# A change to a kernel

A Trainium2 kernel in Tile. Each change is traced through the code before it is run; then its result is given, and at the end why.

## The inputs

From the reference program:

~~~python
kernel_name = 'mk_flamingo_gated_d4_seqx_r4_1f1cdb'
~~~

The reference program's inputs, by name, type and shape:

~~~text
x: float32 [1, 2048, 256]
ctx_1024: float32 [1, 1601, 256]
mask_BxS2_if0: int32 [1, 1601]
mask_BxSxS2_bf0: bool [1, 2048, 1601]
mask_BxS2_bf0: bool [1, 1601]
g_xattn: float32 [4]
g_ffn: float32 [4]
L0_xattn_Wk: float32 [256, 256]
L0_xattn_bk: float32 [256]
L0_xattn_Wv: float32 [256, 256]
L0_xattn_bv: float32 [256]
L0_xattn_Wq: float32 [256, 256]
L0_xattn_bq: float32 [256]
L0_xattn_Woff: float32 [80, 256]
L0_xattn_boff: float32 [80]
L0_xattn_Wo: float32 [256, 256]
L0_xattn_bo: float32 [256]
L0_ffn_w1: float32 [1024, 256]
L0_ffn_conv_w: float32 [1024, 1, 3]
L0_ffn_conv_b: float32 [1024]
L0_ffn_w2: float32 [256, 1024]
L1_xattn_Wq: float32 [256, 256]
L1_xattn_bq: float32 [256]
L1_xattn_Wk: float32 [256, 256]
L1_xattn_bk: float32 [256]
L1_xattn_Wv: float32 [256, 256]
L1_xattn_bv: float32 [256]
L1_xattn_Wo: float32 [256, 256]
L1_xattn_bo: float32 [256]
L1_ffn_w_gate: float32 [1024, 256]
L1_ffn_w_up: float32 [1024, 256]
L1_ffn_w_down: float32 [256, 1024]
L2_xattn_Wq: float32 [256, 256]
L2_xattn_Wk: float32 [256, 256]
L2_xattn_Wv: float32 [256, 256]
L2_xattn_Wo: float32 [256, 256]
L2_ffn_shared_w1: float32 [1024, 256]
L2_ffn_shared_b1: float32 [1024]
L2_ffn_shared_w2: float32 [256, 1024]
L2_ffn_shared_b2: float32 [256]
L2_ffn_router_w: float32 [8, 256]
L2_ffn_router_b: float32 [8]
L2_ffn_spec_w1: float32 [8, 1024, 256]
L2_ffn_spec_b1: float32 [8, 1024]
L2_ffn_spec_w2: float32 [8, 256, 1024]
L2_ffn_spec_b2: float32 [8, 256]
L3_xattn_Wq: float32 [256, 256]
L3_xattn_Wkv: float32 [256, 512]
L3_xattn_Wout: float32 [256, 256]
L3_xattn_bout: float32 [256]
L3_ffn_router_w: float32 [8, 256]
L3_ffn_w1: float32 [8, 1024, 256]
L3_ffn_b1: float32 [8, 1024]
L3_ffn_w2: float32 [8, 256, 1024]
L3_ffn_b2: float32 [8, 256]
~~~

## The kernel

This version passes the check below. Parts that the changes do not touch are left out, as marked.

~~~python
from contextlib import ExitStack
import concourse.bass as bass
import concourse.tile as tile
from concourse import mybir
from concourse.masks import make_causal_mask, make_identity
from concourse._compat import with_exitstack
F32 = mybir.dt.float32
F32R = mybir.dt.float32r
F16 = mybir.dt.float16
BF16 = mybir.dt.bfloat16
I32 = mybir.dt.int32
U32 = mybir.dt.uint32
# ... lines 13 to 15 left out
AX = mybir.AxisListType
P = 128
S = 2048
S2 = 1601
D = 256
H = 16
HD = 16
NK = 5
HK = H * NK
FF = 1024
NE = 8
NC = S // P
EPS = 1e-5
NEG = -1e30
MAGIC = 12582912.0
VW = 17
VT = 4 * VW + 16
SW = (S2 + 3) // 4
TROWS = S2 + 3
# ... lines 35 to 40 stand in the diff
    const = ctx.enter_context(tc.tile_pool(name="const", bufs=1))
    res = ctx.enter_context(tc.tile_pool(name="res", bufs=1))
    sm = ctx.enter_context(tc.tile_pool(name="sm", bufs=2))
    psum = ctx.enter_context(tc.tile_pool(name="psum", bufs=2, space=bass.MemoryType.PSUM))
    dram = ctx.enter_context(tc.tile_pool(name="dram", bufs=1, space=bass.MemoryType.DRAM))
    def ps_two(name):
        return psum.tile([P, 2, 512], F32, tag="mx", name=name)
    def ps_st(name):
        return psum.tile([P, 512], F32, tag="st", name=name)
    def ps_acc(name):
        return psum.tile([P, 512], F32, tag="ac", name=name, bufs=1)
    def ps_one(name):
        return psum.tile([P, 512], F32, tag="ms", name=name, bufs=1)
    def row(pool, ap, n, name, tag=None):
        t = pool.tile([P, n], ap.dtype, tag=tag or name, name=name)
        nc.sync.dma_start(t, ap.partition_broadcast(P))
        return t
    def load(pool, ap, name, tag=None, bufs=None):
        t = pool.tile(list(ap.shape), ap.dtype, tag=tag or name, name=name, bufs=bufs)
        nc.sync.dma_start(t, ap)
        return t
    x = res.tile([P, NC, D], F32, tag="x", name="x")
    for c in range(NC - 1, -1, -4):
# ... lines 64 to 67 left out
    diag = const.tile([P, 3 * P], F32, tag="diag", name="diag")
    nc.gpsimd.memset(diag, 0.0)
    nc.gpsimd.affine_select(
        out=diag, in_=diag, compare_op=ALU.not_equal, fill=1.0, base=P - 1,
        pattern=[[-1, 3 * P]], channel_multiplier=1,
    )
    ident = diag[:, P - 1 : 2 * P - 1]
    down1 = diag[:, P - 2 : 2 * P - 2]
    down1_in = diag[:, 2 * P - 2 : 3 * P - 2]
    up1 = diag[:, P : 2 * P]
    up1_in = diag[0:1, 0:P]
    ident_b = const.tile([P, P], BF16, tag="ident_b", name="ident_b")
    nc.vector.tensor_copy(ident_b, ident)
    cmask = const.tile([P, P], BF16, tag="cmask", name="cmask")
    make_causal_mask(nc, cmask, mask_val=NEG)
    cmaskT = const.tile([P, P], BF16, tag="cmaskT", name="cmaskT")
    nc.gpsimd.memset(cmaskT, 0.0)
    nc.gpsimd.affine_select(
# ... lines 86 to 91 stand in the diff
    nc.scalar.activation(gates, gates, AF.Tanh)
    def gate_x(i):
        return gates[:, i : i + 1]
    def gate_f(i):
        return gates[:, 4 + i : 5 + i]
    def add_gated(pool, c, o, gate, bias=None):
        if bias is not None:
            t = pool.tile([P, D], F32, tag="og", name=f"og_{c}", bufs=1)
            nc.vector.tensor_tensor(t, o, bias, ALU.add)
            o = t
        nc.vector.scalar_tensor_tensor(x[:, c, :], o, gate, x[:, c, :], ALU.mult, ALU.add)
    def rsqrt(out_, v, n, name):
        y = sm.tile([P, n], F32, tag=f"rsy{n}", name=f"rsy_{name}")
        t = sm.tile([P, n], F32, tag=f"rst{n}", name=f"rst_{name}")
        yi = y.bitcast(I32)
        nc.vector.tensor_scalar(yi, v.bitcast(I32), 1, None, ALU.logical_shift_right)
        nc.vector.tensor_scalar(yi, yi, -1.0, float(0x5F3759DF), ALU.mult, ALU.add)
        for k in range(3):
            nc.vector.scalar_tensor_tensor(t, y, -0.5, y, ALU.mult, ALU.mult)
            nc.vector.tensor_tensor(t, t, v, ALU.mult)
# ... lines 112 to 118 stand in the diff
            nc.vector.bn_stats(st, x[:, c0 + i, :])
            nc.vector.bn_aggr(mv[:, i, :], st)
        v = sm.tile([P, n], F32, tag=f"va{n}", name=f"va_{name}")
# ... lines 122 to 128 stand in the diff
                ALU.subtract, ALU.mult,
            )
        return xn
    def turned(xT, xn, n, name):
        for dd in range(2):
            pt = ps_one(f"lnT_{name}_{dd}")
            for i in range(n):
                nc.tensor.transpose(
                    pt[:, i * P : (i + 1) * P], xn[:, i, dd * P : (dd + 1) * P], ident
                )
            nc.scalar.copy(xT[:, dd, : n * P], pt[:, : n * P])
    def quantised(outs, ins, pool, name, width):
        n = len(ins)
        am = sm.tile([P, n, 2], F32, tag=f"am{n}", name=f"am_{name}")
        for i, t in enumerate(ins):
            nc.vector.tensor_reduce(
                am[:, i, 0:1], t, AX.X, ALU.max, apply_absolute_value=True
# ... lines 146 to 150 left out
        for i, (t, o) in enumerate(zip(ins, outs)):
            nc.vector.tensor_scalar(t, t, am[:, i, 1:2], MAGIC, ALU.mult, ALU.add)
            nc.vector.tensor_scalar(o, t, MAGIC, None, ALU.subtract)
        return am[:, :, 0]
    def ternary(out_, w, name, ones):
        ws = const.tile([P, 2], F32, tag=f"ws_{name}", name=f"ws_{name}")
        w = w.rearrange("p c n -> p (c n)")
        nc.vector.tensor_reduce(ws[:, 1:2], w, AX.X, ALU.add, apply_absolute_value=True)
        pt = ps_one(f"wsum_{name}")
        nc.tensor.matmul(pt[:, 0:1], ones, ws[:, 1:2], start=True, stop=True)
        nc.vector.tensor_scalar(
            ws[:, 0:1], pt[:, 0:1], 1.0 / (D * FF), 1e-5, ALU.mult, ALU.max
# ... lines 163 to 165 left out
        nc.vector.tensor_scalar(w, w, MAGIC, 1.0, ALU.subtract, ALU.min)
        nc.vector.tensor_scalar(
            out_.rearrange("p c n -> p (c n)"), w, -1.0, None, ALU.max
        )
        return ws[:, 0:1]
    def power(out_, m, e, name):
        o = out_.bitcast(I32)
        nc.vector.tensor_scalar(out_[:, 0:1], m, 1e-30, None, ALU.max)
        nc.vector.tensor_scalar(o[:, 0:1], o[:, 0:1], 0x7F800000, None, ALU.bitwise_and)
        nc.vector.tensor_scalar(
            o[:, 0:1], o[:, 0:1], -1.0, float((254 + e) << 23), ALU.mult, ALU.add
        )
        nc.vector.tensor_scalar(
            o[:, 1:2], o[:, 0:1], -1.0, float(254 << 23), ALU.mult, ALU.add
        )
    kd = {
        li: dram.tile([H, 64, K2 + (S if li == 3 else 0)], F32, tag=f"kd{li}", name=f"kd{li}")
        for li in (1, 2, 3)
    }
    md = dram.tile([S, K2], BF16, tag="md", name="md")
    w1d = dram.tile([P, 12, FF], F16, tag="w1d", name="w1d")
    w2d = dram.tile([P, 8, D], BF16, tag="w2d", name="w2d")
    wgd = dram.tile([P, 4, FF], BF16, tag="wgd", name="wgd")
    wdd = dram.tile([P, 8, D], BF16, tag="wdd", name="wdd")
    vd = {
        li: dram.tile(
            [4, P, NCK + (NC if li == 3 else 0), VT], F32, tag=f"vd{li}", name=f"vd{li}"
        )
        for li in (1, 2, 3)
    }
    blocks = [(t0, 512) for t0 in range(S - 512, -1, -512)]
    def aux_rows(pool):
        t = pool.tile([P, 8], F32, tag="auxc", name="auxc")
        ti = pool.tile([P, 2], I32, tag="auxi", name="auxi")
        nc.gpsimd.iota(ti[:, 0:1], pattern=[[0, 1]], base=0, channel_multiplier=1)
        nc.vector.tensor_scalar(ti[:, 1:2], ti[:, 0:1], 15, None, ALU.bitwise_and)
        nc.vector.tensor_scalar(ti[:, 0:1], ti[:, 0:1], 47, None, ALU.bitwise_and)
        nc.vector.tensor_copy(t[:, 0:2], ti)
        one, pad, tmp = t[:, 2:3], t[:, 3:4], t[:, 4:5]
        nc.vector.tensor_scalar(pad, t[:, 1:2], float(PADROW), None, ALU.is_equal)
        nc.vector.tensor_scalar(one, t[:, 0:1], 2.5, None, ALU.is_lt)
        lo = 32 + AUXB
        nc.vector.tensor_scalar(tmp, t[:, 0:1], lo - 0.5, None, ALU.is_gt)
        nc.vector.tensor_tensor(one, one, tmp, ALU.add)
        nc.vector.tensor_scalar(tmp, t[:, 0:1], lo + 2.5, None, ALU.is_gt)
        nc.vector.tensor_tensor(one, one, tmp, ALU.subtract)
        return one, pad
    def keys(pool, li, w, bias, src, s0, n_all, at, last=0):
        for ee in range(2):
            hi = pool.tile([P, n_all + last], F32R, tag="khi", name=f"khi{li}_{ee}_{at}")
            lo = pool.tile([P, n_all + last], F32R, tag="klo", name=f"klo{li}_{ee}_{at}")
            for n0 in range(0, n_all, 512):
                n = min(512, n_all - n0)
                pk = ps_st(f"pk{li}_{ee}_{at + n0}")
                for dd in range(2):
                    nc.tensor.matmul(
                        pk[:, :n], w[:, dd, ee * P : (ee + 1) * P],
                        src[:, dd, s0 + n0 : s0 + n0 + n], start=dd == 0, stop=dd == 1,
                    )
                h = hi[:, n0 : n0 + n]
                if bias is None:
                    nc.scalar.copy(h, pk[:, :n])
                    nc.vector.tensor_tensor(
                        lo[:, n0 : n0 + n], pk[:, :n], h.bitcast(F32), ALU.subtract
                    )
                else:
                    b = bias[:, ee : ee + 1]
                    nc.scalar.activation(h, pk[:, :n], AF.Identity, bias=b)
                    nc.vector.scalar_tensor_tensor(
                        lo[:, n0 : n0 + n], pk[:, :n], b, h.bitcast(F32), ALU.add, ALU.subtract
                    )
            for t in (hi, lo) if last else ():
                nc.vector.tensor_copy(
                    t[:, n_all:], t[:, n_all - 1 : n_all].bitcast(F32).to_broadcast([P, last])
# ... lines 240 to 245 left out
    def value_tiles(pool):
        ts = []
        for i in range(3):
# ... lines 249 to 253 left out
            ts.append(t)
        return ts
    def values(ts, li, w, bias, src, s0, n_all, ci0):
        for i in range((n_all + P - 1) // P):
            kp = min(P, n_all - i * P)
            pv = ps_st(f"pv{li}_{ci0 + i}")
            for dd in range(2):
                nc.tensor.matmul(
                    pv[:kp, :D], src[:, dd, s0 + i * P : s0 + i * P + kp], w[:, dd, :],
# ... lines 263 to 267 left out
            if bias is not None:
                nc.vector.tensor_tensor(
                    o4, i4, bias[:kp].rearrange("p (g j d) -> p g j d", g=4, d=HD), ALU.add
# ... lines 271 to 274 left out
    table = dram.tile([H * TROWS, 64], F32, tag="table", name="table")
    def gather_table(pool, cT):
        wk = load(pool, a["L0_wk"], "wk0", tag="wk")
        wv = load(pool, a["L0_wv"], "wv0", tag="wv")
        bk = row(pool, a["L0_bk"], D, "bk0")
        bv = row(pool, a["L0_bv"], D, "bv0")
# ... lines 281 to 287 left out
        for kc in range(NCK):
# ... lines 289 to 291 left out
            pt = ps_st(f"pkv_{kc}")
            for i, (w, bias) in enumerate(((wk, bk), (wv, bv))):
                for dd in range(2):
                    nc.tensor.matmul(
                        pt[:kp, i * D : (i + 1) * D], cT[:, dd, k0 : k0 + kp], w[:, dd, :],
                        start=dd == 0, stop=dd == 1,
                    )
                nc.vector.tensor_tensor(
                    kv[:kp, :, i * HD : (i + 1) * HD],
                    pt[:kp, i * D : (i + 1) * D].rearrange("p (h d) -> p h d", d=HD),
                    bias[:kp].rearrange("p (h d) -> p h d", d=HD),
# ... lines 303 to 306 left out
    def sampled_setup(s0, pool):
        w = {
            "wq": load(s0, a["L0_wq"], "wq0"),
            "woff": load(s0, a["L0_woff"], "woff0"),
            "wo": load(s0, a["L0_wo"], "wo0"),
            "bqp": load(s0, a["L0_bqp"], "bqp0"),
            "bq4": row(s0, a["L0_bq"], D, "bq0"),
            "boff": row(s0, a["L0_boff"], HK, "boff0"),
            "bo": row(s0, a["L0_bo"], D, "bo0"),
        }
        nc.vector.tensor_scalar(w["bq4"], w["bq4"], 0.25, None, ALU.mult)
        mi = pool.tile([P, S2], I32, tag="mi", name="mi")
# ... lines 319 to 321 left out
        ln = s0.tile([P, 4], F32, tag="ln", name="ln")
        L, rL, nL, nan = (ln[:, i : i + 1] for i in range(4))
        nc.vector.tensor_reduce(L, mf, AX.X, ALU.add)
        nc.vector.tensor_scalar(L, L, 1.0, None, ALU.subtract)
# ... lines 326 to 329 left out
        def counted(n, pattern, base, cm, name):
            ti = pool.tile([P, n], I32, tag="ti", name=f"{name}_i")
            view = ti if len(pattern) == 1 else ti.rearrange("p (h k) -> p h k", k=NK)
            nc.gpsimd.iota(view, pattern=pattern, base=base, channel_multiplier=cm)
            t = s0.tile([P, n], F32, tag=name, name=name)
            nc.vector.tensor_copy(t, ti)
# ... lines 336 to 344 left out
    def sampled_in(s2, w, c):
        xn = normed(s2, c, 1, f"s{c}")
        xT = s2.tile([P, 2, P], F32, tag="xT0", bufs=1, name=f"xT0_{c}")
        pt = ps_one(f"xT0p_{c}")
        for dd in range(2):
# ... lines 350 to 361 left out
        for dd in range(2):
# ... lines 363 to 365 left out
        for ee in range(2):
            nc.scalar.activation(
                qT[:, ee, :], pq[:, ee * P : (ee + 1) * P], AF.Identity,
                bias=w["bqp"][:, ee : ee + 1],
# ... lines 370 to 372 left out
        po = ps_one(f"poff_{c}")
# ... lines 374 to 383 left out
        f0 = s2.tile([P, HK], F32, tag="f0", name=f"f0_{c}", bufs=1)
        f1 = s2.tile([P, HK], F32, tag="f1", name=f"f1_{c}", bufs=1)
        L, rL, nL = w["L"], w["rL"], w["nL"]
# ... lines 387 to 406 left out
        for u in range(NU):
            g = s2.tile([P, ku, 64], F32, tag="g", name=f"g_{c}_{u}", bufs=NU + 1)
            for k in range(ku):
                nc.gpsimd.indirect_dma_start(
                    out=g[:, k, :], out_offset=None, in_=table[:, :],
                    in_offset=bass.IndirectOffsetOnAxis(
# ... lines 413 to 418 left out
    def sampled_out(s2, w, c, q4, ww, gs):
# ... lines 420 to 433 left out
        s1 = sm.tile([P, H, NK], F32, tag="s1", name=f"s1_{c}", bufs=2)
# ... lines 435 to 463 left out
        pt = ps_one(f"cxT_{c}")
        for dd in range(2):
# ... lines 466 to 470 left out
        po = ps_one(f"po0_{c}")
        for dd in range(2):
# ... lines 473 to 476 left out
    def conv_setup(f0, pool, ones):
        w1 = load(pool, a["L0_w1"], "L0w1", tag="fw", bufs=1)
        s1 = ternary(w1, w1, "l0w1", ones)
# ... lines 480 to 502 left out
        w2 = load(pool, a["L0_w2"], "L0w2", tag="fw", bufs=1)
# ... lines 504 to 508 left out
        cb = row(f0, a["conv_b"], FF, "cb")
# ... lines 510 to 523 left out
    def conv_in(fp, w, c):
        xn = normed(fp, c, 1, f"c{c}")
# ... lines 526 to 528 left out
        pt = ps_one(f"xqT_{c}")
        for dd in range(2):
# ... lines 531 to 534 left out
        p2 = pt[:, :D].rearrange("p (d n) -> p d n", d=2)
# ... lines 536 to 544 left out
    def conv_chunk(fp, w, c, w1c, w2q):
        sx = w["sx"]
        pt = ps_one(f"cs_{c}")
# ... lines 548 to 564 left out
        for t in range(3):
            ph = ps_two(f"cph_{c}_{t}")
# ... lines 567 to 583 left out
    def down(fp, c, q, w2, coef, name):
        hT = fp.tile([P, 8, P], BF16, tag="p", bufs=7, name=f"{name}hT_{c}")
        pt = ps_two(f"{name}pt_{c}")
# ... lines 587 to 592 left out
        po = ps_one(f"{name}po_{c}")
# ... lines 594 to 598 left out
        for n, dst in (("wg", wgd[:, 0:2, :]), ("wu", wgd[:, 2:4, :]), ("wd", wdd)):
# ... lines 600 to 610 left out
    def gated_chunk(fp, w, c, wg, wd):
        xn = normed(fp, c, 1, f"g{c}")
        q = fp.tile([P, D], BF16, tag="xqb", bufs=1, name=f"gqb_{c}")
        s = quantised([q], [xn[:, 0, :]], fp, f"gx{c}", D)
        pt = ps_one(f"gqT_{c}")
        for dd in range(2):
# ... lines 617 to 620 left out
        xT = fp.tile([P, 2, P], BF16, tag="xTg", bufs=1, name=f"xTg_{c}")
        nc.scalar.copy(xT.rearrange("p d n -> p (d n)"), pt[:, :D])
        h = fp.tile([P, FF], F32, tag="h", name=f"gh_{c}")
        for nh in range(2):
            p2 = ps_two(f"gp_{c}_{nh}")
# ... lines 626 to 639 left out
        nc.vector.tensor_reduce(m, h, AX.X, ALU.max, apply_absolute_value=True)
# ... lines 641 to 652 left out
    for i in range(1):
        mpad_.append(const.tile([P, 4, P], BF16, tag=f"mpad{i}", name=f"mpad{i}"))
# ... lines 655 to 672 left out
    def queries(bp, w, t0, n, qd):
        li = w["li"]
        xn = normed(bp, t0 // P, n // P, f"a{li}_{t0}", tag="h")
        xT = bp.tile([P, 2, n], F32, tag="h", name=f"xTa{li}_{t0}")
# ... lines 677 to 715 left out
    def scored(bp, w, t0, n, g, qd, masks):
        li, mode = w["li"], w["mode"]
        nm = f"{li}_{t0}_{g}"
# ... lines 719 to 727 left out
        for t in range(2):
            h2 = slice(4 * g + 2 * t, 4 * g + 2 * t + 2)
            kt.append(bp.tile([P, kd[li].shape[2]], F32R, tag="kt", name=f"kt{nm}_{t}", bufs=w["kbufs"]))
# ... lines 731 to 733 left out
            q.append(bp.tile([P, n], F32R, tag="q", name=f"q{nm}_{t}", bufs=4))
# ... lines 735 to 740 left out
        for t, i in [(t, i) for t in range(2) for i in range(ni)]:
# ... lines 742 to 766 left out
            for pi, k0 in enumerate(starts):
                ps = ps_two(f"ps{nm}_{i}_{t}_{pi}")
                m0, m1 = max(k0, d0), min(k0 + wd, d0 + P)
# ... lines 770 to 797 left out
        pt = ps_one(f"nm{nm}")
# ... lines 799 to 810 left out
    def weighed(bp, w, t0, n, g, masks, kt, v, q, todo):
        mode, nm, ni = w["mode"], f"{w['li']}_{t0}_{g}", n // P
        acc = ps_acc(f"acc{nm}")
        for m, (ci, k0, kp, at, diagonal) in enumerate(todo):
            ps_ = []
            for j in range(4):
                t, hh = divmod(j, 2)
# ... lines 818 to 834 left out
                p = bp.tile([P, 512], F32, tag="p", name=f"p{nm}_{ci}_{j}", bufs=7)
                nc.scalar.activation(p[:kp, at:n], st[:kp, at:n], AF.Exp)
                ps_.append(p)
            for j, p in enumerate(ps_):
                nc.tensor.matmul(
                    acc[32 * j : 32 * j + 32, at:n], v[:kp, ci, j * VW : j * VW + 32],
                    p[:kp, at:n], start=m == 0, stop=m == len(todo) - 1,
                )
        raw = bp.tile([P, n], F32, tag="raw", name=f"raw{nm}", bufs=1)
        nc.scalar.copy(raw, acc[:, :n])
        return raw
    def settled(bp, w, t0, n, g, raw, o):
        nm, ni = f"{w['li']}_{t0}_{g}", n // P
        tr = ps_one(f"tr{nm}")
        for i in range(ni):
            nc.tensor.transpose(tr[:, i * P : (i + 1) * P], raw[:, i * P : (i + 1) * P], ident)
        tr3 = tr[:, :n].rearrange("p (i e) -> p i e", e=32)
        rs = sm.tile([P, ni * 4], F32, tag="rs", name=f"rs{nm}")
        nc.vector.tensor_scalar(rs, tr3[:, :, HD], 1e-30, None, ALU.max)
        nc.vector.reciprocal(rs, rs)
        nc.vector.tensor_tensor(
            o[:, :, g * 64 : g * 64 + 64].rearrange("p i (j d) -> p i j d", d=HD),
            tr3[:, :, 0:HD].rearrange("p (i j) d -> p i j d", j=4),
            rs.rearrange("p (i j) -> p i j", j=4).unsqueeze(3).to_broadcast([P, ni, 4, HD]),
            ALU.mult,
        )
    def project(bp, w, t0, n, o):
        li = w["li"]
        for i in range(n // P):
            c = t0 // P + i
            pt = ps_one(f"oT{li}_{c}")
            for dd in range(2):
                nc.tensor.transpose(
                    pt[:, dd * P : (dd + 1) * P], o[:, i, dd * P : (dd + 1) * P], ident
                )
            oT = bp.tile([P, 2, P], F32, tag="oT", name=f"oTs{li}_{c}", bufs=1)
            nc.scalar.copy(oT.rearrange("p c n -> p (c n)"), pt[:, :D])
            po = ps_one(f"po{li}_{c}")
            for dd in range(2):
                nc.tensor.matmul(
                    po[:, :D], oT[:, dd, :], w["wo"][:, dd, :], start=dd == 0, stop=dd == 1
                )
            add_gated(bp, c, po[:, :D], gate_x(li), w["bo"])
    def attend(bp, units, finish):
        before = None
        for unit in units + [None]:
            now = None
            if unit is not None:
                now = scored(bp, *unit())
            if before is not None:
                finish(before, weighed(bp, *before))
            before = now
    class Inflow:
        PACE = 84.0
        def __init__(self, pool, w):
            self.pool, self.w = pool, w
            self.c, self.now, self.due = NC, 0.0, 0.0
            self.ahead = sampled_in(pool, w, NC - 1)
# ... lines 893 to 905 left out
    def first_part():
# ... lines 907 to 910 left out
        with ExitStack() as st:
            s0 = st.enter_context(tc.tile_pool(name="s0", bufs=1))
            s2 = st.enter_context(tc.tile_pool(name="s2", bufs=2))
            f0 = st.enter_context(tc.tile_pool(name="f0", bufs=1))
            ap_ = st.enter_context(tc.tile_pool(name="ap", bufs=1))
            EARLY = 4
            with tc.tile_pool(name="pro", bufs=1) as pro:
                cT = pro.tile([P, 2, S2], F32, tag="cT", name="cT")
                nc.sync.dma_start(cT, a["ctxT"].rearrange("(c p) k -> p c k", p=P))
                sw = sampled_setup(s0, pro)
# ... lines 921 to 924 left out
                one, pad = aux_rows(const)
                aux = pro.tile([P, K2], F32R, tag="aux", name="aux")
                kpr = row(pro, a["kpm"], SW, "kpr").bitcast(U8)
                npad = const.tile([P, 1], F32, tag="npad", name="npad")
# ... lines 929 to 931 left out
                cw = conv_setup(f0, pro, ones)
# ... lines 933 to 935 left out
                for li in (1, 2, 3):
                    if li == 1:
# ... lines 938 to 940 left out
                        nc.vector.tensor_scalar(
                            aux[:, S2:], kpr[:, S2 - 1 : S2].to_broadcast([P, K2 - S2]),
# ... lines 943 to 952 left out
                    if li == 3:
                        for n0 in range(0, S, 512):
# ... lines 955 to 959 left out
                    wk = load(pro, a[f"L{li}_wk"], f"L{li}wk", tag="wk")
                    wv = load(pro, a[f"L{li}_wv"], f"L{li}wv", tag="wv")
                    kb = vb = None
                    if li == 1:
                        kb = load(pro, a["L1_bk"], "L1bk")
                        vb = row(pro, a["L1_bv"], D, "L1bv")
                    keys(pro, li, wk, kb, cT, 0, S2, 0, K2 - S2)
# ... lines 967 to 969 left out
                gw = gated_setup(f0, pro, ones)
# ... lines 971 to 979 left out
            bp = st.enter_context(tc.tile_pool(name="bp", bufs=2))
            fp = st.enter_context(tc.tile_pool(name="fp", bufs=1))
            done_in = NC
            for t0, n in blocks:
                c0, c1 = t0 // P, (t0 + n) // P
                for c in range(done_in - 1, max(c0 - 2, -1), -1):
                    inflow.need(c)
                    conv_in(fp, cw, c)
                done_in = max(c0 - 1, 0)
                w1c = load(fp, w1d, f"w1c_{t0}", tag="fwa")
                w2q = load(fp, w2d, f"w2q_{t0}", tag="fwb")
                for c in range(c1 - 1, c0 - 1, -1):
# ... lines 992 to 994 left out
                for li in (1, 2):
# ... lines 996 to 1009 left out
                    if li == 1:
                        wg = load(fp, wgd, f"wg_{t0}", tag="fwa")
                        wd = load(fp, wdd, f"wd_{t0}", tag="fwb")
                        for c in range(c0, c1):
# ... lines 1014 to 1016 left out
    def third_attention(qds):
        with ExitStack() as st:
            ap_ = st.enter_context(tc.tile_pool(name="ap3", bufs=1))
            bp = st.enter_context(tc.tile_pool(name="bp3", bufs=2))
            w = attention_setup(ap_, 3)
            w["kbufs"] = 4
            wk = load(ap_, a["L3_wk"], "L3wk_", tag="wk")
            wv = load(ap_, a["L3_wv"], "L3wv_", tag="wv")
            vts = value_tiles(ap_)
            os_ = {}
            def unit(t0, n, g):
                if g == 0:
                    os_[t0] = bp.tile([P, n // P, D], F32, tag="o", name=f"o3_{t0}")
                    xT = queries(bp, w, t0, n, qds[3, t0])
                    keys(bp, 3, wk, None, xT, 0, n, K2 + t0)
                    values(vts, 3, wv, None, xT, 0, n, NCK + t0 // P)
                return w, t0, n, g, qds[3, t0], None
            def finish(u, raw):
                _, t0, n, g = u[:4]
                settled(bp, *u[:4], raw, os_[t0])
                if g == 3:
                    project(bp, w, t0, n, os_[t0])
            attend(
                bp,
                [
                    (lambda t0=t0, n=n, g=g: unit(t0, n, g))
                    for t0, n in sorted(blocks) for g in range(4)
# ... lines 1044 to 1082 stand in the diff
                rk = rank.unsqueeze(1).to_broadcast([P, 4, NE])
                nc.vector.tensor_reduce(m[:, :, 0:1], r, AX.X, ALU.max)
                nc.vector.tensor_tensor(r, r, wide(0), ALU.subtract)
                nc.scalar.activation(r, r, AF.Exp)
# ... lines 1087 to 1095 stand in the diff
                    nc.vector.tensor_reduce(m[:, :, 2:3], o, AX.X, ALU.max)
# ... lines 1097 to 1167 stand in the diff
        return np.ascontiguousarray(t)
    def split(wT):
        return con(wT.reshape(wT.shape[0] // P, P, wT.shape[1]).transpose(1, 0, 2))
    def byp(t):
        return con(t.reshape(-1, P).T)
    def words(t):
        o = np.zeros((t.shape[0], -(-t.shape[1] // 4) * 4), bool)
        o[:, : t.shape[1]] = t
        return o.view(np.int32)
    o = {
        "x": con(v["x"][0]),
        "ctxT": con(v["ctx_1024"][0].T),
        "mask": con(v["mask_BxS2_if0"][0]),
        "am": words(v["mask_BxSxS2_bf0"][0]),
        "kpm": words(v["mask_BxS2_bf0"])[0],
# ... lines 1183 to 1214 left out
    def experts(i, kind, w1, b1, w2, b2):
        def each(f, t):
            return f(t) if kind == "s" else np.stack([f(u) for u in t])
        o[f"L{i}_{kind}w1"] = each(lambda t: split(t.T), w1)
        o[f"L{i}_{kind}w2"] = each(lambda t: split(t.T), w2)
        o[f"L{i}_{kind}b1"] = each(byp, b1)
        o[f"L{i}_{kind}b2"] = b2
    f = {n[7:]: t for n, t in v.items() if n.startswith("L2_ffn_")}
    experts(2, "s", f["shared_w1"], f["shared_b1"], f["shared_w2"], f["shared_b2"])
    experts(2, "e", f["spec_w1"], f["spec_b1"], f["spec_w2"], f["spec_b2"])
# ... lines 1225 to 1227 left out
    experts(3, "e", f["w1"], f["b1"], f["w2"], f["b2"])
    o["L3_rw"] = split(f["router_w"].T)
    return {n: con(t) for n, t in o.items()}
def _program(arrays):
    import concourse.bacc as bacc
    nc = bacc.Bacc("TRN2", target_bir_lowering=False, num_devices=1)
    aps = {
        n: nc.dram_tensor(f"in_{n}_dram", t.shape, mybir.dt.from_np(t.dtype), kind="ExternalInput").ap()
        for n, t in arrays.items()
    }
    out = nc.dram_tensor("out_0_dram", (S, D), F32, kind="ExternalOutput").ap()
# ... lines 1239 to 1241 left out
def kernel(**inputs):
# ... lines 1243 to 1247 left out
    return r.results[0]["out_0_dram"].reshape(1, S, D)
~~~

## The check

Each version is built for the chip and then run in the instruction-level simulator with its race detector on. The run must end, and the outputs must be finite and agree with the reference within bounds. A version can fail by a data race, a semaphore race, a deadlock, NaN or inf, wrong values, a read of memory that it has not written, or a refusal by the build. The simulator fills memory that was never written with NaN and refuses most reads of bytes that still belong to an earlier tile. Tile gives a tile its slot at its first write; tiles of one tag take their slots in the order in which the code first writes them, while other ready work may be reordered; a deadlock over slots is found when the kernel is built.

## Change 1, to the kernel above

~~~diff
--- before.py
+++ after.py
@@ -35,6 +35,10 @@
 K2 = S2 + 7
 NCK = (S2 + P - 1) // P
 AUX, AUXB, PADROW = 0, 4, 8
+NTB = 12
+WROW = 8 * FF + 2 * NTB
+NT = (2 * S + NE * (P - 1)) // P
+XS = 256.0
 @with_exitstack
 def flamingo_kernel(ctx: ExitStack, tc: tile.TileContext, a: dict, out: bass.AP):
     nc = tc.nc
@@ -86,6 +90,16 @@
         out=cmaskT, in_=cmaskT, compare_op=ALU.is_ge, fill=NEG, base=0,
         pattern=[[1, P]], channel_multiplier=-1,
     )
+    before_b = const.tile([P, P], BF16, tag="before_b", name="before_b")
+    nc.gpsimd.memset(before_b, 1.0)
+    nc.gpsimd.affine_select(
+        out=before_b, in_=before_b, compare_op=ALU.is_gt, fill=0.0, base=0,
+        pattern=[[1, P]], channel_multiplier=-1,
+    )
+    ones_b = const.tile([P, P], BF16, tag="ones_b", name="ones_b")
+    nc.gpsimd.memset(ones_b, 1.0)
+    ones3 = const.tile([3, P], F32, tag="ones3", name="ones3")
+    nc.gpsimd.memset(ones3, 1.0)
     gates = const.tile([P, 8], F32, tag="gates", name="gates")
     nc.sync.dma_start(gates[:, 0:4], a["g_xattn"].partition_broadcast(P))
     nc.sync.dma_start(gates[:, 4:8], a["g_ffn"].partition_broadcast(P))
@@ -112,7 +126,7 @@
             nc.vector.scalar_tensor_tensor(
                 out_ if k == 2 else y, t, 1.5, y, ALU.add, ALU.mult
             )
-    def normed(pool, c0, n, name, tag="xn"):
+    def normed(pool, c0, n, name, tag="xn", out_=None, scale=None):
         mv = sm.tile([P, n, 2], F32, tag=f"mv{n}", name=f"mv_{name}")
         for i in range(n):
             st = sm.tile([P, 6], F32, tag="bnst", name=f"bnst_{name}_{i}")
@@ -122,7 +136,9 @@
         rstd = sm.tile([P, n], F32, tag=f"rstd{n}", name=f"rstd_{name}")
         nc.vector.tensor_scalar(v, mv[:, :, 1], EPS, None, ALU.add)
         rsqrt(rstd, v, n, name)
-        xn = pool.tile([P, n, D], F32, tag=tag, name=f"xn_{name}")
+        if scale is not None:
+            nc.vector.tensor_scalar(rstd, rstd, scale, None, ALU.mult)
+        xn = pool.tile([P, n, D], F32, tag=tag, name=f"xn_{name}") if out_ is None else out_
         for i in range(n):
             nc.vector.tensor_scalar(
                 xn[:, i, :], x[:, c0 + i, :], mv[:, i, 0:1], rstd[:, i : i + 1],
@@ -1044,39 +1060,158 @@
                 ],
                 finish,
             )
+    we = {
+        2: dram.tile([NE + 1, P, WROW], F16, tag="we2", name="we2"),
+        3: dram.tile([NE, P, WROW], F16, tag="we3", name="we3"),
+    }
+    xbuf = dram.tile([NT * P, D], F32, tag="xbuf", name="xbuf")
+    ybuf = dram.tile([NT * P, D], F32, tag="ybuf", name="ybuf")
+    def clear_rows(pool):
+        z = pool.tile([P, D], F32, tag="zrow", name="zrow")
+        nc.vector.memset(z, 0.0)
+        for t in range(NT):
+            nc.sync.dma_start(xbuf[t * P : (t + 1) * P, :], z)
+    def expert_weights(pool, li, n, kind, e):
+        nm = f"{li}_{n}"
+        w1, w2, b1 = (
+            a[f"L{li}_{kind}{w}"] if kind == "s" else a[f"L{li}_{kind}{w}"][e]
+            for w in ("w1", "w2", "b1")
+        )
+        tb = pool.tile([P, NTB], F32, tag="tb", name=f"tb{nm}", bufs=2)
+        nc.sync.dma_start(tb[:, 0:8], b1)
+        raws = []
+        m = sm.tile([P, 4], F32, tag="em", name=f"em{nm}")
+        for i, w in enumerate((w1, w2)):
+            r = pool.tile([P, 2 * FF], F32, tag="eraw", name=f"eraw{nm}_{i}", bufs=3)
+            nc.sync.dma_start(r, w.rearrange("p c n -> p (c n)"))
+            nc.vector.tensor_reduce(
+                m[:, i : i + 1], r, AX.X, ALU.max, apply_absolute_value=True
+            )
+            raws.append(r)
+        nc.vector.tensor_reduce(m[:, 2:3], tb[:, 0:8], AX.X, ALU.max, apply_absolute_value=True)
+        pt = ps_one(f"em{nm}")
+        nc.tensor.transpose(pt[0:3, 0:P], m[:, 0:3], ident)
+        m3 = sm.tile([3, 4], F32, tag="em3", name=f"em3{nm}")
+        nc.vector.tensor_reduce(m3[:, 3:4], pt[0:3, 0:P], AX.X, ALU.max)
+        nc.vector.tensor_scalar(m3[:, 0:3], ident[0:3, 0:3], m3[:, 3:4], None, ALU.mult)
+        nc.tensor.matmul(pt[:, P : P + 3], ones3, m3[:, 0:3], start=True, stop=True)
+        s = sm.tile([P, 8], F32, tag="es", name=f"es{nm}")
+        nc.vector.tensor_copy(s[:, 0:3], pt[:, P : P + 3])
+        nc.vector.tensor_scalar(s[:, 3:4], s[:, 0:1], 256.0, s[:, 2:3], ALU.mult, ALU.add)
+        p1, p2, ph = (sm.tile([P, 2], F32, tag=f"ep{i}", name=f"ep{i}{nm}") for i in range(3))
+        power(p1, s[:, 0:1], 12, nm)
+        power(p2, s[:, 1:2], 12, nm)
+        power(ph, s[:, 3:4], 13, nm)
+        nc.vector.tensor_scalar(tb[:, 8:9], p1[:, 1:2], 1.0 / XS, None, ALU.mult)
+        nc.vector.tensor_copy(tb[:, 9:10], ph[:, 0:1])
+        nc.vector.tensor_tensor(tb[:, 10:11], ph[:, 1:2], p2[:, 1:2], ALU.mult)
+        nc.vector.memset(tb[:, 11:12], 0.0)
+        nc.sync.dma_start(we[li][n, :, 8 * FF : WROW], tb.bitcast(F16))
+        for i, (r, p) in enumerate(zip(raws, (p1, p2))):
+            o = pool.tile([P, 2, 2 * FF], F16, tag="eout", name=f"eout{nm}_{i}", bufs=2)
+            nc.scalar.mul(o[:, 0, :], r, p[:, 0:1])
+            nc.vector.scalar_tensor_tensor(
+                o[:, 1, :], r, p[:, 0:1], o[:, 0, :], ALU.mult, ALU.subtract
+            )
+            nc.scalar.dma_start(
+                we[li][n, :, i * 4 * FF : (i + 1) * 4 * FF], o.rearrange("p a n -> p (a n)")
+            )
+    def expert(pool, nm, wt, xh, n, out_):
+        w1 = wt[:, 0 : 4 * FF].rearrange("p (a d f) -> p a d f", a=2, d=2)
+        w2 = wt[:, 4 * FF : 8 * FF].rearrange("p (a k d) -> p a k d", a=2, k=8)
+        tb = wt[:, 8 * FF : WROW].bitcast(F32)
+        hh = pool.tile([P, 2, 8, n], F16, tag="hh", name=f"hh{nm}", bufs=2)
+        nf = 1024 // n
+        for f0 in range(0, 8, nf):
+            ph = ps_two(f"eh{nm}_{f0}").rearrange("p a n -> p (a n)").rearrange(
+                "p (f n) -> p f n", n=n
+            )
+            h = pool.tile([P, nf, n], F32, tag="eh", name=f"h{nm}_{f0}", bufs=2)
+            for f in range(nf):
+                fs = slice((f0 + f) * P, (f0 + f + 1) * P)
+                for k, (dd, aw, ax) in enumerate(
+                    (d, *u) for d in range(2) for u in ((0, 0), (0, 1), (1, 0))
+                ):
+                    nc.tensor.matmul(
+                        ph[:, f, :], w1[:, aw, dd, fs], xh[:, ax, dd, :],
+                        start=k == 0, stop=k == 5,
+                    )
+                nc.scalar.activation(
+                    h[:, f, :], ph[:, f, :], AF.Gelu_apprx_tanh,
+                    bias=tb[:, f0 + f : f0 + f + 1], scale=tb[:, 8:9],
+                )
+            h0, h1 = hh[:, 0, f0 : f0 + nf, :], hh[:, 1, f0 : f0 + nf, :]
+            nc.vector.tensor_scalar(h0, h, tb[:, 9:10], None, ALU.mult)
+            nc.vector.scalar_tensor_tensor(h1, h, tb[:, 9:10], h0, ALU.mult, ALU.subtract)
+        for i in range(n // P):
+            py = ps_st(f"ey{nm}_{i}")
+            for k in range(8):
+                for u, (ah, aw) in enumerate(((0, 0), (0, 1), (1, 0))):
+                    nc.tensor.matmul(
+                        py[:, :D], hh[:, ah, k, i * P : (i + 1) * P], w2[:, aw, k, :],
+                        start=k == 0 and u == 0, stop=k == 7 and u == 2,
+                    )
+            out_(i, py[:, :D], tb[:, 10:11])
     def moe(li, shared, eps):
         L = f"L{li}"
+        nb = NE + 1 if shared else NE
         with tc.tile_pool(name=f"{L}m", bufs=1) as m0, tc.tile_pool(name=f"{L}n", bufs=2) as m2:
-            xT = m0.tile([P, 2, S], F32, tag="xTm", name=f"{L}xTm")
             rw = load(m0, a[f"{L}_rw"], f"{L}rw")
             rb = row(m0, a[f"{L}_rb"], NE, f"{L}rb") if shared else None
+            b2 = m0.tile([nb, D], F32, tag="b2", name=f"{L}b2")
+            nc.sync.dma_start(b2[0:NE, :], a[f"{L}_eb2"])
+            if shared:
+                nc.sync.dma_start(b2[NE:nb, :], a[f"{L}_sb2"].unsqueeze(0))
             rank = m0.tile([P, NE], F32, tag="rank", name=f"{L}rank")
             ranki = m0.tile([P, NE], I32, tag="ranki", name=f"{L}ranki")
             nc.gpsimd.iota(ranki, pattern=[[-1, NE]], base=NE, channel_multiplier=0)
             nc.vector.tensor_copy(rank, ranki)
             pr = m0.tile([P, NC, NE], F32, tag="pr", name=f"{L}pr")
-            comb = m0.tile([P, NC, NE], F32, tag="comb", name=f"{L}comb")
+            comb = m0.tile([P, NC, nb], F32, tag="comb", name=f"{L}comb")
+            if shared:
+                nc.vector.memset(comb[:, :, NE:nb], 1.0)
+            hot = [m0.tile([P, NC, NE], F32, tag=f"hot{k}", name=f"{L}hot{k}") for k in range(2)]
+            wk = m0.tile([P, NC, 2], F32, tag="wk", name=f"{L}wk")
             acc = m0.tile([P, NC, D], F32, tag="acc", name=f"{L}acc")
+            xn = m0.tile([P, NC, D], F32, tag="xnm", name=f"{L}xnm")
+            if shared:
+                wt = m0.tile([P, WROW], F16, tag="wts", name=f"{L}wts")
+                nc.sync.dma_start(wt, we[li][NE])
             for b in range(4):
-                xn = normed(m2, 4 * b, 4, f"{L}{b}")
-                turned(xT[:, :, 512 * b : 512 * b + 512], xn, 4, f"{L}{b}")
+                bs = slice(4 * b, 4 * b + 4)
+                normed(None, 4 * b, 4, f"{L}{b}", out_=xn[:, bs, :], scale=XS)
+                xT = m2.tile([P, 2, 512], F32, tag="xTm", name=f"{L}xTm_{b}")
+                if shared:
+                    xh = m2.tile([P, 2, 2, 512], F16, tag="xhm", name=f"{L}xhm_{b}")
+                for dd in range(2):
+                    pt = ps_one(f"{L}lnT_{b}_{dd}")
+                    for i in range(4):
+                        nc.tensor.transpose(
+                            pt[:, i * P : (i + 1) * P], xn[:, 4 * b + i, dd * P : (dd + 1) * P],
+                            ident,
+                        )
+                    nc.scalar.copy(xT[:, dd, :], pt)
+                    if shared:
+                        nc.scalar.copy(xh[:, 0, dd, :], pt)
+                        nc.vector.tensor_tensor(
+                            xh[:, 1, dd, :], xT[:, dd, :], xh[:, 0, dd, :], ALU.subtract
+                        )
                 pl = ps_acc(f"{L}pl_{b}")
                 for i in range(4):
-                    c = 4 * b + i
                     for dd in range(2):
                         nc.tensor.matmul(
-                            pl[:, i * NE : (i + 1) * NE], xT[:, dd, c * P : (c + 1) * P],
+                            pl[:, i * NE : (i + 1) * NE], xT[:, dd, i * P : (i + 1) * P],
                             rw[:, dd, :], start=dd == 0, stop=dd == 1,
                         )
-                bs = slice(4 * b, 4 * b + 4)
                 r = pr[:, bs, :]
                 pl = pl[:, : 4 * NE].rearrange("p (c e) -> p c e", e=NE)
                 if shared:
-                    nc.vector.tensor_tensor(
-                        r, pl, rb.unsqueeze(1).to_broadcast([P, 4, NE]), ALU.add
+                    nc.vector.scalar_tensor_tensor(
+                        r, pl, 1.0 / XS, rb.unsqueeze(1).to_broadcast([P, 4, NE]),
+                        ALU.mult, ALU.add,
                     )
                 else:
-                    nc.vector.tensor_copy(r, pl)
+                    nc.vector.tensor_scalar(r, pl, 1.0 / XS, None, ALU.mult)
                 m = sm.tile([P, 4, 3], F32, tag="rm", name=f"{L}rm_{b}")
                 def wide(i):
                     return m[:, :, i : i + 1].to_broadcast([P, 4, NE])
@@ -1087,9 +1222,8 @@
                 nc.vector.tensor_reduce(m[:, :, 0:1], r, AX.X, ALU.add)
                 nc.vector.reciprocal(m[:, :, 0:1], m[:, :, 0:1])
                 nc.vector.tensor_tensor(r, r, wide(0), ALU.mult)
-                hot = []
                 for k in range(2):
-                    o = sm.tile([P, 4, NE], F32, tag=f"hot{k}", name=f"{L}hot{k}_{b}")
+                    o = hot[k][:, bs, :]
                     nc.vector.tensor_reduce(m[:, :, k : k + 1], r, AX.X, ALU.max)
                     nc.vector.tensor_tensor(o, r, wide(k), ALU.is_equal)
                     nc.vector.tensor_tensor(o, o, rk, ALU.mult)
@@ -1097,71 +1231,156 @@
                     nc.vector.tensor_tensor(o, wide(2), rk, ALU.is_equal)
                     if k == 0:
                         nc.vector.scalar_tensor_tensor(r, o, -2.0, r, ALU.mult, ALU.add)
-                    hot.append(o)
                 nc.vector.tensor_tensor(m[:, :, 2:3], m[:, :, 0:1], m[:, :, 1:2], ALU.add)
                 if eps:
                     nc.vector.tensor_scalar(m[:, :, 2:3], m[:, :, 2:3], eps, None, ALU.add)
                 nc.vector.reciprocal(m[:, :, 2:3], m[:, :, 2:3])
                 for k in range(2):
                     nc.vector.tensor_tensor(
-                        m[:, :, k : k + 1], m[:, :, k : k + 1], m[:, :, 2:3], ALU.mult
-                    )
-                    nc.vector.tensor_tensor(hot[k], hot[k], wide(k), ALU.mult)
-                nc.vector.tensor_tensor(comb[:, bs, :], hot[0], hot[1], ALU.add)
-            experts = ([("s", 0)] if shared else []) + [("e", e) for e in range(NE)]
-            for n, (kind, e) in enumerate(experts):
-                src = [a[f"{L}_{kind}{w}"] for w in ("w1", "w2", "b1", "b2")]
-                if kind == "e":
-                    src = [s[e] for s in src]
-                pool = m0
-                w1 = load(pool, src[0], f"{L}w1_{n}", tag="fa", bufs=2)
-                w2 = load(pool, src[1], f"{L}w2_{n}", tag="fb", bufs=2)
-                b1 = load(m2, src[2], f"{L}b1_{n}", tag="b1")
-                b2 = row(m2, src[3], D, f"{L}b2_{n}", tag="b2")
-                for b in range(4):
-                    hT = m2.tile([P, 8, 512], F32, tag="hTm", name=f"{L}hT_{n}_{b}")
-                    for f2 in range(4):
-                        ph = ps_two(f"{L}ph_{n}_{b}_{f2}")
-                        for u in range(2):
-                            f = 2 * f2 + u
-                            for dd in range(2):
-                                nc.tensor.matmul(
-                                    ph[:, u, :], w1[:, dd, f * P : (f + 1) * P],
-                                    xT[:, dd, 512 * b : 512 * b + 512], start=dd == 0, stop=dd == 1,
-                                )
-                            nc.scalar.activation(
-                                hT[:, f, :], ph[:, u, :], AF.Gelu_apprx_tanh, bias=b1[:, f : f + 1]
-                            )
-                    for i in range(4):
+                        wk[:, bs, k : k + 1], m[:, :, k : k + 1], m[:, :, 2:3], ALU.mult
+                    )
+                t = sm.tile([P, 4, NE], F32, tag="rt", name=f"{L}rt_{b}")
+                cb = comb[:, bs, 0:NE]
+                w0, w1 = (wk[:, bs, k : k + 1].to_broadcast([P, 4, NE]) for k in range(2))
+                nc.vector.tensor_tensor(t, hot[1][:, bs, :], w1, ALU.mult)
+                nc.vector.tensor_tensor(cb, hot[0][:, bs, :], w0, ALU.mult)
+                nc.vector.tensor_tensor(cb, cb, t, ALU.add)
+                for i in range(4):
+                    c = 4 * b + i
+                    pt = ps_one(f"{L}cT_{c}")
+                    nc.tensor.transpose(pt[0:nb, 0:P], comb[:, c, :], ident)
+                    ct = m2.tile([nb, P], F32, tag="ct", name=f"{L}ct_{c}")
+                    nc.scalar.copy(ct, pt[0:nb, 0:P])
+                    nc.tensor.matmul(pt[:, D : 2 * D], ct, b2, start=True, stop=True)
+                    nc.scalar.copy(acc[:, c, :], pt[:, D : 2 * D])
+                if shared:
+                    def add(i, y, s, b=b):
                         c = 4 * b + i
-                        po = (ps_acc if i % 2 else ps_one)(f"{L}pe_{n}_{c}")
-                        for f in range(8):
-                            nc.tensor.matmul(
-                                po[:, :D], hT[:, f, i * P : (i + 1) * P], w2[:, f, :],
-                                start=f == 0, stop=f == 7,
-                            )
-                        if kind == "s":
-                            nc.vector.tensor_tensor(acc[:, c, :], po[:, :D], b2, ALU.add)
-                        else:
-                            t = m2.tile([P, D], F32, tag="og", name=f"{L}oe_{n}_{c}")
-                            nc.vector.tensor_tensor(t, po[:, :D], b2, ALU.add)
-                            we = comb[:, c, e : e + 1]
-                            if n == 0:
-                                nc.vector.tensor_scalar(acc[:, c, :], t, we, None, ALU.mult)
-                            else:
-                                nc.vector.scalar_tensor_tensor(
-                                    acc[:, c, :], t, we, acc[:, c, :], ALU.mult, ALU.add
-                                )
-                        if n == len(experts) - 1:
-                            add_gated(m2, c, acc[:, c, :], gate_f(li))
+                        nc.vector.scalar_tensor_tensor(
+                            acc[:, c, :], y, s, acc[:, c, :], ALU.mult, ALU.add
+                        )
+                    expert(m2, f"{L}s{b}", wt, xh, 512, add)
+            def wide3(name):
+                return m0.tile([P, NC, NE], F32, tag=name, name=f"{L}{name}")
+            cnt = m0.tile([P, NC, NE], BF16, tag="cnt", name=f"{L}cnt")
+            nc.vector.tensor_tensor(cnt, hot[0], hot[1], ALU.add)
+            pc = ps_acc(f"{L}pc")
+            n1 = NC * NE
+            cf = cnt.rearrange("p c e -> p (c e)")
+            nc.tensor.matmul(pc[:, 0:n1], before_b, cf, start=True, stop=True)
+            nc.tensor.matmul(pc[:, n1 : 2 * n1], ones_b, cf, start=True, stop=True)
+            tot, s0, s1 = wide3("tot"), wide3("sc0"), wide3("sc1")
+            nc.vector.tensor_copy(
+                tot, pc[:, n1 : 2 * n1].rearrange("p (c e) -> p c e", e=NE)
+            )
+            src = tot
+            for k in range(4):
+                d, dst = 1 << k, (s0, s1)[k % 2]
+                nc.vector.tensor_copy(dst[:, 0:d, :], src[:, 0:d, :])
+                nc.vector.tensor_tensor(
+                    dst[:, d:, :], src[:, d:, :], src[:, : NC - d, :], ALU.add
+                )
+                src = dst
+            e8 = m0.tile([P, 4, NE], F32, tag="e8", name=f"{L}e8")
+            i8 = m0.tile([P, NE], I32, tag="i8", name=f"{L}i8")
+            nc.vector.tensor_scalar(e8[:, 0, :], src[:, NC - 1, :], float(P - 1), None, ALU.add)
+            nc.vector.tensor_copy(i8, e8[:, 0, :])
+            nc.vector.tensor_scalar(i8, i8, 7, None, ALU.logical_shift_right)
+            nc.vector.tensor_copy(e8[:, 0, :], i8)
+            nc.vector.tensor_copy(e8[:, 1, :], e8[:, 0, :])
+            cur = 1
+            for d in (1, 2, 4):
+                o = 3 - cur
+                nc.vector.tensor_copy(e8[:, o, 0:d], e8[:, cur, 0:d])
+                nc.vector.tensor_tensor(
+                    e8[:, o, d:], e8[:, cur, d:], e8[:, cur, : NE - d], ALU.add
+                )
+                cur = o
+            nc.vector.tensor_tensor(e8[:, 3, :], e8[:, cur, :], e8[:, 0, :], ALU.subtract)
+            nc.vector.tensor_scalar(e8[:, 3, :], e8[:, 3, :], float(P), None, ALU.mult)
+            nc.vector.tensor_tensor(src, src, tot, ALU.subtract)
+            nc.vector.tensor_tensor(
+                src, src, pc[:, 0:n1].rearrange("p (c e) -> p c e", e=NE), ALU.add
+            )
+            nc.vector.tensor_tensor(
+                src, src, e8[:, 3:4, :].to_broadcast([P, NC, NE]), ALU.add
+            )
+            posf = m0.tile([P, 2, NC], F32, tag="posf", name=f"{L}posf")
+            pos = m0.tile([P, 2, NC], I32, tag="pos", name=f"{L}pos")
+            for k in range(2):
+                nc.vector.tensor_tensor(hot[k], hot[k], src, ALU.mult)
+                nc.vector.tensor_reduce(posf[:, k, :], hot[k], AX.X, ALU.add)
+            nc.vector.tensor_copy(pos, posf)
+            ti = m0.tile([1, NT], I32, tag="ti", name=f"{L}ti")
+            nc.gpsimd.iota(ti, pattern=[[1, NT]], base=0, channel_multiplier=0)
+            tf = m0.tile([1, 2, NT], F32, tag="tf", name=f"{L}tf")
+            nc.vector.tensor_copy(tf[:, 0, :], ti)
+            tq = m0.tile([1, NT, NE], F32, tag="tq", name=f"{L}tq")
+            nc.vector.tensor_tensor(
+                tq, tf[:, 0, :].unsqueeze(2).to_broadcast([1, NT, NE]),
+                e8[0:1, cur : cur + 1, :].to_broadcast([1, NT, NE]), ALU.is_ge,
+            )
+            nc.vector.tensor_reduce(tf[:, 1, :], tq, AX.X, ALU.add)
+            nc.vector.tensor_scalar(tf[:, 1, :], tf[:, 1, :], float(NE - 1), None, ALU.min)
+            nc.vector.tensor_copy(ti, tf[:, 1, :])
+            for c in range(NC):
+                for k in range(2):
+                    nc.gpsimd.indirect_dma_start(
+                        out=xbuf[:, :],
+                        out_offset=bass.IndirectOffsetOnAxis(
+                            ap=pos[:, k, c : c + 1].bitcast(U32), axis=0
+                        ),
+                        in_=xn[:, c, :], in_offset=None,
+                    )
+            for t in range(NT):
+                v = nc.values_load(
+                    ti[0:1, t : t + 1], engines=[mybir.EngineType.SP], min_val=0, max_val=NE - 1
+                )
+                wt = m2.tile([P, WROW], F16, tag="wt", name=f"{L}wt_{t}", bufs=3)
+                nc.sync.dma_start(
+                    wt, we[li][bass.ds(v, 1), :, :].rearrange("a p n -> (a p) n")
+                )
+                xr = m2.tile([P, D], F32, tag="xr", name=f"{L}xr_{t}", bufs=3)
+                nc.scalar.dma_start(xr, xbuf[t * P : (t + 1) * P, :])
+                xh = m2.tile([P, 2, 2, P], F16, tag="xh", name=f"{L}xh_{t}")
+                pt = ps_one(f"{L}xp_{t}")
+                for dd in range(2):
+                    nc.tensor.transpose(
+                        pt[:, dd * P : (dd + 1) * P], xr[:, dd * P : (dd + 1) * P], ident
+                    )
+                p2 = pt[:, :D].rearrange("p (d n) -> p d n", d=2)
+                nc.scalar.copy(xh[:, 0, :, :], p2)
+                nc.vector.tensor_tensor(xh[:, 1, :, :], p2, xh[:, 0, :, :], ALU.subtract)
+                def put(i, y, s, t=t):
+                    yo = m2.tile([P, D], F32, tag="yo", name=f"{L}yo_{t}", bufs=3)
+                    nc.vector.tensor_scalar(yo, y, s, None, ALU.mult)
+                    nc.scalar.dma_start(ybuf[t * P : (t + 1) * P, :], yo)
+                expert(m2, f"{L}e{t}", wt, xh, P, put)
+            for c in range(NC):
+                for k in range(2):
+                    g = m2.tile([P, D], F32, tag="yg", name=f"{L}yg_{c}_{k}", bufs=8)
+                    nc.gpsimd.indirect_dma_start(
+                        out=g, out_offset=None, in_=ybuf[:, :],
+                        in_offset=bass.IndirectOffsetOnAxis(
+                            ap=pos[:, k, c : c + 1].bitcast(U32), axis=0
+                        ),
+                    )
+                    nc.vector.scalar_tensor_tensor(
+                        acc[:, c, :], g, wk[:, c, k : k + 1], acc[:, c, :], ALU.mult, ALU.add
+                    )
+                add_gated(m2, c, acc[:, c, :], gate_f(li))
+                if li == 3:
+                    nc.sync.dma_start(out[c * P : (c + 1) * P, :], x[:, c, :])
     qds = first_part()
+    with tc.tile_pool(name="ew", bufs=1) as ew:
+        clear_rows(ew)
+        for n in range(NE + 1):
+            expert_weights(ew, 2, n, "e" if n < NE else "s", n)
+        for n in range(NE):
+            expert_weights(ew, 3, n, "e", n)
     moe(2, True, 0.0)
     third_attention(qds)
     moe(3, False, 1e-8)
-    for c in range(0, NC, 4):
-        nc.sync.dma_start(
-            out[c * P : (c + 4) * P, :].rearrange("(c p) d -> p c d", p=P), x[:, c : c + 4, :]
-        )
 def _layout(v):
     import numpy as np
     def con(t):
~~~

### Trace

1. Hunks in order.
 - Constants: NTB=12, WROW=8·1024+24=8216, NT=(4096+8·127)//128=5112//128=39, XS=256.
 - const pool gains before_b, ones_b (BF16 [P,P]) and ones3 [3,P].
 - `normed` gains `out_` and `scale`.
 - New DRAM tiles we2, we3, xbuf, ybuf; new functions `clear_rows`, `expert_weights`, `expert`.
 - `moe` goes from dense experts to sorted rows: xnm, hot, wk, pos, ti, then scatter, 39 tiles, gather.
 - Calls: pool `ew` after `first_part()`; the output DMA moves into `moe(3)`.

2. Prefix matrix. The select value is j − p, kept at 1.0 where `is_gt` 0, so before_b[k,m]=1 for m>k. The matmul gives sum over k of before_b[k,m]·cf[k,n]: an exclusive count of earlier tokens in the chunk. ones_b gives chunk totals. cnt is 0/1 in BF16, so sums are exact in fp32.

3. `pc`: one bank, columns 0–127 and 128–255, both `start=True`. Does the second start harm the first? The Trainium skill states that first_mm clears bits, not data, over the bank; neither group accumulates afterwards. Harmless.

4. Scan over chunks: k=0 d=1 tot→s0; k=1 d=2 s0→s1; k=2 d=4 s1→s0; k=3 d=8 s0→s1. src ends as s1, inclusive; no step writes its own source. Row 15 is the expert total.

5. Tiles per expert: (n+127)>>7 in i8. Scan of 8: cur=1, d=1→2, d=2→1, d=4→2; cur=2. Slot 3 = (inclusive − own)·128. Then src − tot + within-chunk + base. A total of ceilings is at most 39, so pos ≤ 4991, inside 4992 rows. Exact in fp32.

6. Expert of a tile: `tq` counts e with t ≥ inclusive[e]. With t=0 and two tiles for expert 0 this is 0; t=2 gives 1; trailing tiles give 8, clamped by `float(NE - 1)` to 7. The index stays in 0..7; an unused tile computes finite values.

7. hot: `o = hot[k][:, bs, :]` ends as one-hot after the rank compare. The old multiply by the weight is gone, and wk holds the weights. cnt reads hot before `hot[k]*src`; posf sums one nonzero entry per token. comb = hot0·w0 + hot1·w1, and column 8 is set to 1.0 for the shared expert, so acc = comb@b2 includes the shared bias. b2 rows 0–7 and 8 are both loaded before use; layer 3 has nb=8 and no ninth row.

8. Scale. rstd·256 is exact; `1.0 / XS` restores the router. Normalised |x| ≤ about 16, so at most about 4096 in F16. `power(...,12)` yields 2^(139−E), so |w|·p lies below 2^13. The h bound is 256·max|w1|+max|b1|, as the L1 norm of a normalised row of 256 is at most 256; e=13 keeps hh below 2^14. tb[:,8]=p1⁻¹/256 undoes both factors, tb[:,10] undoes ph and p2. Three of the four hi/lo products are kept, leaving an error near 2^-22. Wrong values are not seen here.

9. Column maxima: transpose of m[:,0:3] gives [3,128]; m column 3 is unwritten but unread. m3[:,0:3]=ident·max, then ones3 ([3,128]) times [3,3] gives [128,3] broadcast. `m3[:, 3:4]` is written before it is read as a scalar. The tile pt holds both halves, ordered as one tile.

10. Packed row. tb is [P,12] F32, bitcast to 24 F16, columns 8192–8215, byte 16384: aligned for the F32 view. Columns 0–7 bias, 8, 9, 10 written, 11 memset. Question: may a low half of an fp32 bias look like an F16 NaN? It may, at about 1 in 32 for arbitrary mantissas. The move is F16 to F16 by DMA with no cast, so the bytes survive; compute engines read only the F32 view. Whether the finite check inspects such DMA bytes is not shown; this stays a residual risk.

11. PSUM in `expert`. n=512: nf=2, one bank per f. n=128: nf=8, four f in one bank, each group of six finished before the next start. Does the activation of f meet the matmul of f+1 in one bank? The Trainium skill calls that a collision, but both go through the one tile from `ps_two`, which is ordered by bank. Tags mx 2×2, st 2, ac 1, ms 1 make 8 banks, unchanged.

12. Operands. `scalar_tensor_tensor(acc, y, s, acc)` has one PSUM tensor, the other in SBUF. Scale and bias of the activation are [128,1] F32. gpsimd is given no PSUM. PSUM writes by the PE are F32. All legal.

13. xbuf. `clear_rows` writes all 39·128 rows. Scatters write unique rows, since pos is a permutation into disjoint ranges; no duplicate index inside a DMA. Layer 3 padding rows keep layer 2 rows: finite, in range, never gathered. ybuf: every t calls `put`, so all rows are written before the gathers, and the DRAM tile orders them. `we[li][bass.ds(v, 1)...]` may read any expert, and all 9 or 8 are written with columns 0–8215 complete: 0–4095, 4096–8191, 8192–8215.

14. Slots. wt, xr and yo take 3 bufs, yg 8, hh 2; each is consumed within its own iteration. eraw takes 3 with two per expert, freed by the two outputs. ct and xTm are released in order. No later tile of a tag is needed to free an earlier one.

15. Space for layer 2. m0: 16384·2 + 16432 + small items ≈ 56.5 kB. m2: xTm 8192, xhm 8192, ct 1024, hh 32768, eh 8192, wt 49296, xr 3072, xh 2048, yo 3072, yg 8192 = 124048. Together about 176 KiB; x adds 16. About 15 KiB remains under 208 for const and sm, whose visible tiles are roughly 8 KiB. Some of their lines are left out, so the exact total cannot be formed.

16. Registers. 39 `values_load` calls per layer on SP each feed one DMA; if hoisted, up to 39 values live at once. The Trainium skill does not say how many registers there are; no failure can be derived. ti is rewritten by the final copy before the loads, and iota's earlier value is copied to tf first.

17. Output: `if li == 3` stores x chunk c after `add_gated`, all 16 chunks, shape [128,256]. The removed loop covered the same rows.

18. Weighing: no certain fault appears. The riskiest access is the runtime-indexed load of wt, closed by the clamp to NE−1 and by the full writes of we2/we3. Residual risks are a build refusal over space or registers, then the NaN-looking halves of tb. The forecast is a pass.

Verdict before the run: it passes the check (chance of passing: 70 in 100).

### Result

The version produced NaN or inf.

~~~text
NonfiniteError: tb2_0_26323 has 32 nan elements, 1.0416666666666665%
~~~

## Trying a fix

Step 10's residual risk. `tb2_0` is the first packed table; 32 at 1.0416…% makes 3072 elements, the 128×24 F16 view in `tb.bitcast(F16)`, not 1536 F32 values. Both later F16 loads of `wt` repeat the slip, so every transfer of the row needs an F32 view.

~~~diff
--- before.py
+++ after.py
@@ -1062,6 +1062,6 @@
             )
     we = {
-        2: dram.tile([NE + 1, P, WROW], F16, tag="we2", name="we2"),
-        3: dram.tile([NE, P, WROW], F16, tag="we3", name="we3"),
+        2: dram.tile([NE + 1, P, WROW // 2], F32, tag="we2", name="we2"),
+        3: dram.tile([NE, P, WROW // 2], F32, tag="we3", name="we3"),
     }
     xbuf = dram.tile([NT * P, D], F32, tag="xbuf", name="xbuf")
@@ -1107,5 +1107,5 @@
         nc.vector.tensor_tensor(tb[:, 10:11], ph[:, 1:2], p2[:, 1:2], ALU.mult)
         nc.vector.memset(tb[:, 11:12], 0.0)
-        nc.sync.dma_start(we[li][n, :, 8 * FF : WROW], tb.bitcast(F16))
+        nc.sync.dma_start(we[li][n, :, 4 * FF : WROW // 2], tb)
         for i, (r, p) in enumerate(zip(raws, (p1, p2))):
             o = pool.tile([P, 2, 2 * FF], F16, tag="eout", name=f"eout{nm}_{i}", bufs=2)
@@ -1115,5 +1115,6 @@
             )
             nc.scalar.dma_start(
-                we[li][n, :, i * 4 * FF : (i + 1) * 4 * FF], o.rearrange("p a n -> p (a n)")
+                we[li][n, :, i * 2 * FF : (i + 1) * 2 * FF],
+                o.rearrange("p a n -> p (a n)").bitcast(F32),
             )
     def expert(pool, nm, wt, xh, n, out_):
@@ -1177,5 +1178,5 @@
             if shared:
                 wt = m0.tile([P, WROW], F16, tag="wts", name=f"{L}wts")
-                nc.sync.dma_start(wt, we[li][NE])
+                nc.sync.dma_start(wt.bitcast(F32), we[li][NE])
             for b in range(4):
                 bs = slice(4 * b, 4 * b + 4)
@@ -1339,5 +1340,5 @@
                 wt = m2.tile([P, WROW], F16, tag="wt", name=f"{L}wt_{t}", bufs=3)
                 nc.sync.dma_start(
-                    wt, we[li][bass.ds(v, 1), :, :].rearrange("a p n -> (a p) n")
+                    wt.bitcast(F32), we[li][bass.ds(v, 1), :, :].rearrange("a p n -> (a p) n")
                 )
                 xr = m2.tile([P, D], F32, tag="xr", name=f"{L}xr_{t}", bufs=3)
~~~

The table now moves as finite F32. A pair of finite F16 weights is also finite as F32, because an F32 exponent of all ones would need an all-ones F16 exponent in the upper half. Byte offsets and sizes stay: 4096 + 12 words make 16432 bytes. New risk is the wider view of `o` and `wt` in the DMA patterns, besides later faults in `moe` not yet reached. A pass is likely. Chance of passing: 80 in 100.

The patched version passed the check.

The run confirms that no finite check objects once the row moves as F32; no chip ran the patched version. The patch only quiets the check: the same bytes reach the same offsets, and no part of the change or overlap is given up. "every transfer of the row needs an F32 view" is too wide: the store of `o` carries weights alone and needs it only because the patch made `we` F32. The five edits were not tested singly.

## Why change 1 failed

The deciding rule is that the simulator judges values in the dtype that a DMA names. It is read from the element count in the message. Before the change `b1 = load(m2, src[2], f"{L}b1_{n}", tag="b1")` moved the biases in their own dtype. Only the checker objects: a DMA without a cast copies bytes, as the Trainium skill's DMA page describes; no chip run is shown.

The trace in hindsight. Step 10 asked the right question and gave the right rate, about 1 in 32. It then stopped at "this stays a residual risk", without multiplying by the 1024 low halves of each bias table. About 32 hits in the first table, and 17 tables in all, make the pattern practically certain for ordinary fp32 biases.

What was left open was whether the check looks at bytes moved by a DMA. That the bytes survive speaks for the chip and says nothing about a value check. The check asks for finite outputs, but it also lists "NaN or inf" among the failures without naming a place, so intermediate tiles could not be ruled out.

Step 18 then ranked space and registers above it, though steps 15 and 16 had found no failure there, and the patched version passed with both unchanged. Its "riskiest access", the load of `wt`, was not the one refused: the message names `tb2_0`, which only the store of `tb.bitcast(F16)` views as F16.

To carry over. When a change moves data by DMA under a float dtype that is not its own, count the elements whose exponent bits, as that dtype reads them, can all be set: the simulator's finite check may read them as NaN or inf although the copy keeps every byte.
